# A change to a kernel

A Trainium2 kernel in raw Bass. Each change is traced through the code before it is run; then its result is given, and at the end why.

## The reference

~~~python
import numpy as np
import jax
import jax.numpy as jnp
def _softmax(x, axis=-1):
    return jax.nn.softmax(x, axis=axis)
def _gelu(x):
    return jax.nn.gelu(x, approximate=True)
def _silu(x):
    return jax.nn.silu(x)
def _sigmoid(x):
    return jax.nn.sigmoid(x)
def _layernorm(x, axis=-1, eps=1e-5):
    m = jnp.mean(x, axis=axis, keepdims=True)
    v = jnp.var(x, axis=axis, keepdims=True)
    return (x - m) / jnp.sqrt(v + eps)
def _scatter_add(tgt, idx, src, axis=0):
    return tgt.at[idx].add(src)
def _segment_sum(src, seg, n):
    return jax.ops.segment_sum(src, seg, n)
kernel_name = 'mk_adj_preln_d1_adj_256_335a5b'
def setup_inputs(seed: int = 0):
    np.random.seed(seed)
    _w = jnp.asarray
    def _rec_inputs():
        import jax
        import jax.numpy as jnp
        _gk = jax.random.key(seed)
        x = -0.000929 + 1 * jax.random.normal(jax.random.fold_in(_gk, 1), (8192, 256), jnp.float32)
        _a = jax.random.bernoulli(jax.random.fold_in(_gk, 2), 0.00390625, (8192, 8192))
        _a = jnp.logical_or(_a, jnp.eye(8192, dtype=bool))
        _af = _a.astype(jnp.float32)
        _af = _af * jax.random.uniform(jax.random.fold_in(_gk, 3), (8192, 8192), jnp.float32, 0.05, 1)
        adj = _af
        return x, adj
    x, adj = _rec_inputs()
    def _L0_gnn_setup():
        import jax, jax.numpy as jnp
        import numpy as np
        N = 4096
        IN = 256
        H = 8
        D = 32
        ALPHA = 0.2
        key = jax.random.key(seed)
        ks = jax.random.split(key, 9)
        xav = lambda k, sh: jax.random.normal(k, sh, jnp.float32) * np.float32(np.sqrt(2.0 / (sh[0] + sh[-1])))
        return {'x': jax.random.normal(ks[0], (N, IN), jnp.float32), 'adj_matrix': jax.random.uniform(ks[1], (N, N), jnp.float32), 'W': xav(ks[2], (H * D, IN)), 'We': xav(ks[3], (H, 1)), 'be': jnp.zeros((H,), jnp.float32), 'a_src': xav(ks[4], (H, D)), 'a_dst': xav(ks[5], (H, D)), 'Wr': xav(ks[6], (H * D, IN)), 'br': jnp.zeros((H * D,), jnp.float32)}
    _L0_gnn_all = _L0_gnn_setup()
    _L0_gnn_in = {k: v for k, v in _L0_gnn_all.items() if k in ('W', 'We', 'be', 'a_src', 'a_dst', 'Wr', 'br', )}
    del _L0_gnn_all
    return {
        "x": x,
        "adj": adj,
        "L0_gnn_W": _L0_gnn_in["W"],
        "L0_gnn_We": _L0_gnn_in["We"],
        "L0_gnn_be": _L0_gnn_in["be"],
        "L0_gnn_a_src": _L0_gnn_in["a_src"],
        "L0_gnn_a_dst": _L0_gnn_in["a_dst"],
        "L0_gnn_Wr": _L0_gnn_in["Wr"],
        "L0_gnn_br": _L0_gnn_in["br"],
    }
def reference(x, adj, L0_gnn_W, L0_gnn_We, L0_gnn_be, L0_gnn_a_src, L0_gnn_a_dst, L0_gnn_Wr, L0_gnn_br):
    import jax
    import jax.numpy as jnp
    def _L0_gnn_ref(x, adj_matrix, W, We, be, a_src, a_dst, Wr, br):
        import jax, jax.numpy as jnp
        import numpy as np
        N = 4096
        IN = 256
        H = 8
        D = 32
        ALPHA = 0.2
        n = x.shape[0]
        h = (x @ W.T).reshape(n, H, D)
        s_src = jnp.einsum('nhd,hd->nh', h, a_src)
        s_dst = jnp.einsum('nhd,hd->nh', h, a_dst)
        attn = s_src[:, None, :] + s_dst[None, :, :]
        attn = attn + adj_matrix[:, :, None] * We[:, 0] + be
        mask = (adj_matrix > 0)[:, :, None]
        attn = jnp.where(mask, attn, -jnp.inf)
        attn = jax.nn.leaky_relu(attn, ALPHA)
        attn = jax.nn.softmax(attn, axis=1)
        h_out = jnp.einsum('ijh,jhd->ihd', attn, h).reshape(n, H * D)
        return h_out + x @ Wr.T + br
    h = jnp.maximum(_layernorm(x, axis=-1), 0.0)
    x = x + _L0_gnn_ref(h, adj, L0_gnn_W, L0_gnn_We, L0_gnn_be, L0_gnn_a_src, L0_gnn_a_dst, L0_gnn_Wr, L0_gnn_br)
    return x
_drawn_inputs = setup_inputs
def setup_inputs(seed=0):
    import zlib
    import numpy as np
    out = dict(_drawn_inputs(seed))
    spreads = {'L0_gnn_be': (0.0, 0.8), 'L0_gnn_br': (0.0, 0.1)}
    factors = {'L0_gnn_We': 3.947, 'L0_gnn_a_src': 2.776}
    for name, (base, spread) in spreads.items():
        noise = np.random.default_rng([zlib.crc32(name.encode()), seed]).standard_normal(out[name].shape)
        drawn = base * np.exp(spread * noise) if base else spread * noise
        out[name] = jnp.asarray(drawn.astype(out[name].dtype))
    for name, factor in factors.items():
        out[name] = (out[name] * factor).astype(out[name].dtype)
    return out
~~~

## The kernel

This version passes the check below. Parts that the changes do not touch are left out, as marked.

~~~python
import concourse.bass as bass
from concourse import mybir
from contextlib import ExitStack
F32 = mybir.dt.float32
BF16 = mybir.dt.bfloat16
U32 = mybir.dt.uint32
I32 = mybir.dt.int32
ALU = mybir.AluOpType
ACT = mybir.ActivationFunctionType
AX = mybir.AxisListType
P = 128
ALPHA = 0.2
EPS = 1e-5
SEG = 256
SLOTS = 64
SHORT = 48
MID = 56
FIRM = 40
GS = 16
NG = SLOTS // GS
NS = SHORT // GS
SHARE = 12
ROWS = 2 * SHORT + SLOTS - SHORT
CODE = 8192
PAD = -3.0e38
FLOOR = -5.0e37
CHUNK = 64
MAIN, SLOW = 0, 1
def build(nc, x, adj, W, We, be, a_src, a_dst, Wr, br, out):
    N, IN = x.shape
    H, D = a_src.shape
    E = D + 1
    C = H * E
    CS = C + H
    T = N // P
    NSEG = N // SEG
    KC = IN // P
    HC = H // KC
    XQ = 4
    CNT = 512
    NCNT = N // CNT
    NCH = N // CHUNK
    h_rows = nc.dram_tensor("h_rows", (N, C), F32, kind="Internal").ap()
    ht_rows = nc.dram_tensor("ht_rows", (N, IN), F32, kind="Internal").ap()
    ctx = ExitStack()
    with ctx:
        def sb(name, shape, dt=F32):
            return ctx.enter_context(nc.sbuf_tensor(name, shape, dt))
        def ps(name, shape):
            return ctx.enter_context(nc.psum_tensor(name, shape, F32))
        def sem(name):
            return ctx.enter_context(nc.semaphore(name))
        ident = sb("ident", [P, P])
        ones = sb("ones", [1, P])
        br_row = sb("br_row", [1, IN])
# ... lines 56 to 61 left out
        used = [T * IN]
        def before(*shape):
            n = 1
            for k in shape:
                n *= k
            used[0] += n
            flat = gath[:, used[0] - n:used[0]]
            return flat.rearrange("p (a b) -> p a b", a=shape[0]) if len(shape) == 2 else flat
        w_nat, wr_nat = before(KC, IN), before(KC, IN)
        w_t = before(KC, CS)
        stats = before(T, 6)
        hn, h_t = before(2, IN), before(4, IN)
        h_row = before(4, C)
        mom, rstd, nmr = before(3, T), before(T), before(T)
        seg_i = before(NSEG, 8).bitcast(I32)
        be_row = before(H)
        adj_t = sb("adj_t", [P, 2, N])
        seg_base = sb("seg_base", [P, NSEG * 8])
        row_i = sb("row_i", [P, 1], I32)
        row_id = sb("row_id", [P, 1])
        top_v = sb("top_v", [P, NSEG * 8])
        top_j = sb("top_j", [P, NSEG * 8], U32)
        key_hi = sb("key_hi", [P, NSEG * 8], U32)
        key_lo = sb("key_lo", [P, NSEG * 8], U32)
        code = top_j
        col = key_lo[:, :].bitcast(F32)
        junk = key_hi[:, :].bitcast(F32)
        list_hi = sb("list_hi", [P, SLOTS], U32)
        list_lo = sb("list_lo", [P, SLOTS], U32)
        nb, vhi = key_hi[:, 0:SLOTS], key_hi[:, SLOTS:2 * SLOTS]
        own = key_lo[:, 0:SLOTS].bitcast(F32)
        pen = sb("pen", [P, 2, SLOTS])
        vlist = sb("vlist", [P, 2, SLOTS], U32)
        idx = sb("idx", [P, 2, SLOTS], U32)
        score0 = sb("score0", [P, 2, SLOTS * H])
        sgn = sb("sgn", [P, CNT], BF16)
# ... lines 98 to 110 left out
        gmax = sb("gmax", [P, H])
# ... lines 112 to 114 left out
        x_tile = sb("x_tile", [P, 2, IN])
        ht_in = sb("ht_in", [P, 2, IN])
        o_buf = sb("o_buf", [P, 2, IN])
# ... lines 118 to 120 left out
        p_b = [ps(f"p_b{i}", [P, IN]) for i in range(2)]
# ... lines 122 to 124 left out
        cells = gath[:, :].rearrange("p (a e) -> p a e", e=E)
        def row(b, s):
            return b * SHORT + s if s < SHORT else SHORT + s
# ... lines 128 to 135 left out
        norm_ok = sem("norm_ok")
        hn_ok = sem("hn_ok")
        tr_ok = sem("tr_ok")
        ht_ok = sem("ht_ok")
        mm_ok = sem("mm_ok")
        hrow_ok = sem("hrow_ok")
        h_st = [sem(f"h_st{i}") for i in range(2)]
        ht_st = [sem(f"ht_st{i}") for i in range(2)]
        base_ok = sem("base_ok")
        adj_in = [sem(f"adj_in{i}") for i in range(2)]
        segs_done = sem("segs_done")
        count_ok = sem("count_ok")
        kept_ok = sem("kept_ok")
# ... lines 149 to 151 left out
        rows_in = [[sem(f"rows_in{b}_{g}") for g in range(NG)] for b in range(2)]
        z_ok = sem("z_ok")
        p_ok = sem("p_ok")
        w_ok = sem("w_ok")
        sum_ok = sem("sum_ok")
# ... lines 157 to 160 left out
        x_ld = [sem(f"x_ld{i}") for i in range(2)]
# ... lines 162 to 167 left out
        sl_x = sem("sl_x")
# ... lines 169 to 177 left out
        passed = {k: sem(f"passed_{k}") for k in ("sp", "pool", "act", "dve", "pe")}
        def wait_reg(eng, name, sm, value):
            eng.wait_ge(sm, value)
            eng.sem_inc(passed[name], 1)
        block = ctx.enter_context(nc.Block())
        @block.sync
        def _(sp):
# ... lines 185 to 194 left out
            sp.dma_start(adj_t[:, 0, :], adj[0:P, :]).then_inc(adj_in[0], 16)
            xt = x.rearrange("(t p) c -> p t c", p=P)
            for q in range(XQ):
                a, b = q * T // XQ, (q + 1) * T // XQ
                sp.dma_start(x_sb[:, a:b, :], xt[:, a:b, :]).then_inc(x_in[q], 16)
            sp.dma_start(adj_t[:, 1, :], adj[P:2 * P, :]).then_inc(adj_in[1], 16)
            with sp.Fori(0, T // 4) as i:
                for q in range(2):
                    pair = bass.ds((4 * i + 2 * q) * P, 2 * P)
                    wait_reg(sp, "sp", ht_ok, 4 * i + 2 * q + 4)
                    sp.dma_start(ht_rows[pair, :].rearrange("(k p) c -> p k c", p=P),
                                 h_t[:, 2 * q:2 * q + 2, :]).then_inc(ht_st[q], 16)
                    wait_reg(sp, "sp", hrow_ok, 4 * i + 2 * q + 4)
                    sp.dma_start(h_rows[pair, :].rearrange("(k p) c -> p k c", p=P),
                                 h_row[:, 2 * q:2 * q + 2, :]).then_inc(h_st[q], 16)
            for q in range(2):
                sp.wait_ge(ht_st[q], 16 * (T // 4) + 16)
            def load_x(t, b):
                wait_reg(sp, "sp", o_ok, t + 1)
                sp.dma_start(x_tile[:, b, :], x[bass.ds(t * P, P), :]).then_inc(x_ld[b], 16)
                sp.dma_start(ht_in[:, b, :], ht_rows[bass.ds(t * P, P), :]).then_inc(ht_ld[b], 16)
            def load_adj(t, b):
                wait_reg(sp, "sp", segs_done, t + 1)
                wait_reg(sp, "sp", count_ok, t + 1)
                sp.dma_start(adj_t[:, b, :], adj[bass.ds((t + 2) * P, P), :]).then_inc(adj_in[b], 16)
            def store_o(t, b):
                wait_reg(sp, "sp", o_ok, t + 3)
                sp.dma_start(out[bass.ds(t * P, P), :], o_buf[:, b, :]).then_inc(o_st[b], 16)
            load_x(0, 0)
            load_adj(0, 0)
# ... lines 225 to 240 left out
            with sp.If(flagged > 0):
                with sp.Fori(0, T) as t:
                    flag = sp.value_load(todo[0:1, t, 0:1], min_val=0, max_val=1)
                    nth = sp.value_load(todo[0:1, t, 1:2], min_val=0, max_val=T)
                    with sp.If(flag > 0):
                        wait_reg(sp, "sp", sl_free, nth * NCH + 1)
                        sp.dma_start(x_tile[:, 0, :], x[bass.ds(t * P, P), :]).then_inc(sl_x, 16)
                        sp.dma_start(ht_in[:, 0, :], ht_rows[bass.ds(t * P, P), :]).then_inc(sl_ht, 16)
                        with sp.Fori(0, NCH) as i:
                            wait_reg(sp, "sp", sl_free, nth * NCH + i + 1)
                            sp.dma_start(slots[:, 0:CHUNK, :],
                                         h_rows[bass.ds(i * CHUNK, CHUNK), :].partition_broadcast(P)).then_inc(sl_h, 16)
                            sp.dma_start(v_in, adj[bass.ds(t * P, P), bass.ds(i * CHUNK, CHUNK)]).then_inc(sl_v, 16)
                        wait_reg(sp, "sp", sl_o, nth + 1)
                        sp.dma_start(out[bass.ds(t * P, P), :], o_buf[:, 0, :]).then_inc(sl_st, 16)
                        wait_reg(sp, "sp", sl_st, 16 * nth + 32)
        @block.gpsimd
        def _(pool):
            nc.gpsimd.memset(ident[:, :], 0.0).then_inc(base_ok, 1)
            nc.gpsimd.memset(ones[:, :], 1.0).then_inc(consts, 1)
            nc.gpsimd.iota(seg_i[:, :, :], [[SEG, NSEG], [0, 8]], base=CODE, channel_multiplier=0).then_inc(base_ok, 1)
            nc.gpsimd.iota(row_i[:, :], [[0, 1]], base=0, channel_multiplier=1).then_inc(base_ok, 1)
            pool.wait_ge(base_ok, 3)
            nc.gpsimd.affine_select(out=ident[:, :], in_=ident[:, :], compare_op=ALU.not_equal, fill=1.0,
                                    base=0, pattern=[[-1, P]], channel_multiplier=1).then_inc(consts, 1)
            nc.gpsimd.memset(gath[:, used[0]:ROWS * C], 0.0).then_inc(consts, 1)
            for b in range(2):
                pool.wait_ge(h_st[b], 16 * (T // 4) + 16)
                pool.wait_ge(ht_st[b], 16 * (T // 4) + 16)
            def gather(b, s):
                pool.indirect_dma_start(slots[:, row(b, s), :], None, h_rows[:, :],
                                        bass.IndirectOffsetOnAxis(ap=idx[:, b, s:s + 1], axis=0)
                                        ).then_inc(rows_in[b][s // GS], 16)
            def gather_tile(t, b):
                wait_reg(pool, "pool", list_ok, t + 1)
                longest = pool.value_load(plan[0:1, b, 0:1], min_val=0, max_val=SLOTS)
                for s in range(SLOTS):
                    if s < FIRM:
                        if s % GS == 0:
                            wait_reg(pool, "pool", sum_ok, NG * t + s // GS + 1)
                        gather(b, s)
                    else:
                        with pool.If(longest > s):
                            if s % GS == 0:
                                wait_reg(pool, "pool", sum_ok, NG * t + 2 * NG)
                            gather(b, s)
            with pool.Fori(0, T // 2) as i:
# ... lines 288 to 290 left out
        def _(act):
            def count(t, b, loads):
                wait_reg(act, "act", adj_in[b], loads)
                wait_reg(act, "act", kept_ok, t + 1)
                for q in range(NCNT):
                    act.drain()
                    nc.scalar.activation(sgn[:, :], adj_t[:, b, q * CNT:(q + 1) * CNT], ACT.Relu)
                    act.drain()
                    last = nc.scalar.activation(sgn[:, :], sgn[:, :], ACT.Sign,
                                                accum_out=npos[:, b, q:q + 1])
                last.then_inc(count_ok, 1)
# ... lines 302 to 305 left out
            def norm(t, b):
                wait_reg(act, "act", tr_ok, t + 1)
                nc.scalar.activation(hn[:, b, :], x_sb[:, t, :], ACT.Relu, scale=rstd[:, bass.ds(t, 1)],
                                     bias=nmr[:, bass.ds(t, 1)]).then_inc(hn_ok, 1)
            def evacuate(t, b, i):
                wait_reg(act, "act", mm_ok, t + 3)
                if b % 2 == 0:
                    wait_reg(act, "act", h_st[b // 2], 16 * i + 16)
                nc.scalar.activation(s_src[:, t, :], p_a[b % 2][:, C:CS], ACT.Copy)
                nc.scalar.activation(h_row[:, b, :], p_a[b % 2][:, 0:C], ACT.Copy).then_inc(hrow_ok, 1)
# ... lines 316 to 325 left out
            def score_edges(t, b):
                wait_reg(act, "act", v_ok, t + 1)
                s0 = score0[:, b, :].rearrange("p (s h) -> p s h", h=H)
                for h in range(H):
                    last = nc.scalar.activation(s0[:, :, h], vlist[:, b, :].bitcast(F32), ACT.Identity,
                                                scale=we_row[:, h:h + 1], bias=s_src[:, t, h:h + 1])
                last.then_inc(score0_ok, 1)
            def exps(t, b):
                wait_reg(act, "act", z_ok, t + 1)
                wait_reg(act, "act", sum_ok, NG * t + 2 * NG)
                nc.scalar.activation(cells[:, b * SHORT * H:(b + 1) * SHORT * H, D], z[:, 0:SHORT * H], ACT.Exp)
                nc.scalar.activation(cells[:, 2 * SHORT * H:, D], z[:, SHORT * H:], ACT.Exp).then_inc(p_ok, 1)
                act.drain()
                for a in range(row(b, SHORT - SHARE) * H, row(b, SHORT - 1) * H + H):
                    last = nc.scalar.activation(cells[:, a, 0:D], cells[:, a, 0:D], ACT.Copy, scale=cells[:, a, D:E])
                last.then_inc(a_ok, 1)
            act.wait_ge(src_ok, 1)
            act.wait_ge(consts, 3)
# ... lines 344 to 355 left out
            with act.If(flagged > 0):
                with act.Fori(0, T) as t:
                    flag = act.value_load(todo[0:1, t, 0:1], min_val=0, max_val=1)
                    nth = act.value_load(todo[0:1, t, 1:2], min_val=0, max_val=T)
                    with act.If(flag > 0):
                        with act.Fori(0, NCH) as i:
                            wait_reg(act, "act", sl_z, nth * NCH + i + 1)
                            nc.scalar.activation(cells[:, 0:CHUNK * H, D], score0[:, 0, :], ACT.Exp)
                            nc.scalar.activation(corr[:, :], dmax[:, :], ACT.Exp).then_inc(sl_p, 1)
        @block.tensor
        def _(pe):
            def turn(t):
                wait_reg(pe, "pe", kept_ok, t + 3)
                nc.tensor.transpose(p_st[0:1, 0:P], kept[:, 0:1], ident[:, :])
                nc.tensor.transpose(p_st[0:1, P:2 * P], kept[:, 1:2], ident[:, :]).then_inc(worst_tr, 1)
            pe.wait_ge(consts, 2)
            pe.wait_ge(w_in, 16 * (5 + 2 * KC))
            n = 0
            for nat in (w_nat, wr_nat):
                for c in range(KC):
                    for k in range(KC):
                        if n >= 2:
                            pe.wait_ge(wtr_used, n - 1)
                        nc.tensor.transpose(p_tr[n % 2][:, 0:P], nat[:, c, k * P:(k + 1) * P],
                                            ident[:, :]).then_inc(wtr_ok, 1)
                        n += 1
            pe.wait_ge(diag_ok, 1)
# ... lines 383 to 389 left out
            def tr(t, b):
                wait_reg(pe, "pe", hn_ok, t + 1)
                wait_reg(pe, "pe", ht_ok, t + 1)
                for k in range(KC):
                    last = nc.tensor.transpose(p_tr[b][:, k * P:(k + 1) * P], hn[:, b, k * P:(k + 1) * P], ident[:, :])
                last.then_inc(tr_ok, 1)
            def project(t, b):
                wait_reg(pe, "pe", ht_ok, t + 3)
                wait_reg(pe, "pe", hrow_ok, t + 1)
                for k in range(KC):
                    last = nc.tensor.matmul(p_a[b % 2][:, :], h_t[:, b, k * P:(k + 1) * P], w_t[:, k, :],
                                            start=(k == 0), stop=(k == KC - 1))
                last.then_inc(mm_ok, 1)
# ... lines 403 to 411 left out
            def part(t, b, g, stop, n, size=GS):
                wait_reg(pe, "pe", w_ok, NG * t + g + 1)
                if g == NS - 1:
                    wait_reg(pe, "pe", a_ok, t + 1)
                for s in range(g * GS, g * GS + size):
                    last = nc.tensor.matmul(p_a[b][:, 0:C], ident[:, :], slots[:, row(b, s), :],
                                            start=(s == 0), stop=(stop and s == g * GS + size - 1))
                last.then_inc(sum_ok, n)
            def residual(b):
                for k in range(KC):
                    nc.tensor.matmul(p_b[b][:, :], ht_in[:, b, k * P:(k + 1) * P], wr_t[:, k, :],
                                     start=(k == 0), stop=False)
                return nc.tensor.matmul(p_b[b][:, :], ones[0:1, :], br_row[0:1, :], start=False, stop=True)
            def sums(t, b, i):
                wait_reg(pe, "pe", list_ok, t + 1)
                longest = pe.value_load(plan[0:1, b, 0:1], min_val=0, max_val=SLOTS)
                wait_reg(pe, "pe", o_ok, t + 1)
                wait_reg(pe, "pe", ht_ld[b], 16 * i + 16)
                residual(b)
                for g in range(NS - 1):
                    part(t, b, g, False, 1)
                with pe.If(longest > SHORT):
                    part(t, b, NS - 1, False, 1)
                    with pe.If(longest > MID):
                        part(t, b, NS, True, 1)
                    with pe.Else():
                        part(t, b, NS, True, 1, MID - SHORT)
                with pe.Else():
                    part(t, b, NS - 1, True, 1 + NG - NS)
            with pe.Fori(0, T // 2 - 1) as i:
                for b in range(2):
# ... lines 443 to 448 left out
            flagged = pe.value_load(total[0:1, 0:1], min_val=0, max_val=T)
            with pe.If(flagged > 0):
                with pe.Fori(0, T) as t:
                    flag = pe.value_load(todo[0:1, t, 0:1], min_val=0, max_val=1)
                    nth = pe.value_load(todo[0:1, t, 1:2], min_val=0, max_val=T)
                    with pe.If(flag > 0):
                        wait_reg(pe, "pe", sl_ht, 16 * nth + 16)
                        residual(0).then_inc(sl_res, 1)
                        with pe.Fori(0, NCH) as i:
                            wait_reg(pe, "pe", sl_p, nth * NCH + i + 1)
                            wait_reg(pe, "pe", sl_w, nth * NCH + i + 1)
                            for s in range(CHUNK):
                                last = nc.tensor.matmul(p_a[0][:, 0:C], ident[:, :], slots[:, s, :],
                                                        start=(s == 0), stop=(s == CHUNK - 1))
                            last.then_inc(sl_sum, 1)
        @block.vector
        def _(v):
            V = nc.vector
            def bc(ap, shape, axis):
                return ap.unsqueeze(axis).broadcast_to(shape)
            for sm, n in ((tr_ok, 2), (ht_ok, 2), (mm_ok, 2), (hrow_ok, 2), (kept_ok, 2),
                          (o_ok, 2), (sum_ok, 2 * NG), (sl_free, 1), (sl_st, 16),
                          *((st, 16) for st in (*h_st, *ht_st, *o_st))):
                v.sem_inc(sm, n)
            V.memset(a_diag[:, :, :], 0.0)
            V.memset(cum[:, :, :], 0.0)
            V.memset(z[:, :], 0.0)
            V.memset(ords[:, :], 0.0)
            v.wait_ge(w_in, 16 * (5 + 2 * KC))
            v.drain()
            for n in range(2):
                for c in range(KC):
                    for q in range(HC):
                        r = slice(q * D, (q + 1) * D)
# ... lines 483 to 496 left out
                        n += 1
            for k in range(KC):
                v.wait_ge(wtr_ok, n + k + 1)
                V.tensor_copy(w_t[:, k, C:CS], p_b[k][:, 0:H])
                V.tensor_copy(heads[:, k, :, D], p_b[k][:, H:2 * H]).then_inc(wtr_used, 1)
            v.wait_ge(base_ok, 3)
            V.tensor_copy(seg_base[:, :], seg_i[:, :, :].rearrange("p n k -> p (n k)"))
            V.tensor_copy(row_id[:, :], row_i[:, :])
            def f(ap):
                return ap.bitcast(F32)
            def pack(t, b, loads):
                wait_reg(v, "dve", adj_in[b], loads)
                for n in range(NSEG):
                    V.max(top_v[:, 8 * n:8 * n + 8], adj_t[:, b, n * SEG:(n + 1) * SEG])
                v.drain()
                for n in range(NSEG):
                    last = V.max_index(top_j[:, 8 * n:8 * n + 8], top_v[:, 8 * n:8 * n + 8],
                                       adj_t[:, b, n * SEG:(n + 1) * SEG])
                last.then_inc(segs_done, 1)
                v.drain()
                V.tensor_tensor(col, top_j[:, :], seg_base[:, :], ALU.add)
                V.tensor_scalar(junk, top_v[:, :], 0.0, 0.0, ALU.is_gt, ALU.add, accum_out=kept[:, 0:1])
                V.tensor_scalar(top_v[:, :], top_v[:, :], 0.0, None, ALU.max)
                v.drain()
                V.scalar_tensor_tensor(code[:, :], top_v[:, :], 0.0, col, ALU.is_gt, ALU.mult)
                v.drain()
                V.tensor_scalar(key_hi[:, :], code[:, :], 16, None, ALU.logical_shift_left)
                v.drain()
                bits = top_v[:, :].bitcast(U32)
                V.scalar_tensor_tensor(key_lo[:, :], bits, 0xFFFF, key_hi[:, :], ALU.bitwise_and, ALU.bitwise_or)
                v.drain()
                V.scalar_tensor_tensor(key_hi[:, :], bits, 16, key_hi[:, :], ALU.logical_shift_right, ALU.bitwise_or)
                v.drain()
                def largest(r, extra=()):
                    s = slice(8 * r, 8 * r + 8)
                    for lst, key in ((list_hi, key_hi), (list_lo, key_lo)):
                        V.max(f(lst[:, s]), f(key[:, :]))
                    for step in extra:
                        step()
                def strike(r, extra=()):
                    s = slice(8 * r, 8 * r + 8)
                    for lst, key in ((list_hi, key_hi), (list_lo, key_lo)):
                        V.match_replace(f(key[:, :]), f(lst[:, s]), f(key[:, :]), 0.0)
                    for step in extra:
                        step()
                def rank(r, between=(), after=()):
                    largest(r, between)
                    v.drain()
                    strike(r, after)
                    v.drain()
                def counted_row():
                    wait_reg(v, "dve", count_ok, t + 1)
                    V.tensor_reduce(kept[:, 1:2], npos[:, b, :], axis=AX.X, op=ALU.add)
                def lost():
                    V.tensor_tensor(kept[:, 1:2], kept[:, 1:2], kept[:, 0:1], ALU.not_equal)
                def flag_row():
                    V.scalar_tensor_tensor(kept[:, 1:2], kept[:, 0:1], float(SLOTS), kept[:, 1:2],
                                           ALU.is_gt, ALU.max).then_inc(kept_ok, 1)
                def longest_row():
                    wait_reg(v, "dve", worst_tr, t + 1)
                    V.tensor_reduce(worst[:, :], p_st[0:1, :].rearrange("p (a q) -> p a q", q=P), axis=AX.X, op=ALU.max)
                def flag_tile():
                    V.tensor_copy(flags[0:1, bass.ds(t, 1)], worst[:, 1:2])
                    V.tensor_scalar(cut[:, 0:1], worst[:, 0:1], float(SLOTS), None, ALU.min)
                def parts_over():
                    for n, g in enumerate((NS - 1, NS)):
                        V.tensor_scalar(cut[:, n + 1:n + 2], cut[:, 0:1], float(-GS * g),
                                        FIRM % GS if n == 0 else 0.0, ALU.add, ALU.max)
                def parts_count():
                    V.tensor_scalar(cut[:, 1:], cut[:, 1:], float(GS), 16.0, ALU.min, ALU.mult)
                def counted():
                    V.tensor_tensor(cum[:, b, 1:], cum[:, b, 1:], cut[:, 1:], ALU.add)
                    V.tensor_copy(cum[:, b, 0:1], cut[:, 0:1])
                def make_plan():
                    V.tensor_copy(plan[:, b, :], cum[:, b, :]).then_inc(plan_self, 1)
# ... lines 572 to 578 left out
                largest(last)
                wait_reg(v, "dve", plan_self, t + 1)
                longest = v.value_load(plan[0:1, b, 0:1], min_val=0, max_val=SLOTS)
                v.drain()
                with v.If(longest > SHORT):
# ... lines 584 to 591 left out
                    with v.Else():
                        V.memset(list_hi[:, MID:], 0)
                        V.memset(list_lo[:, MID:], 0)
                with v.Else():
                    V.memset(list_hi[:, SHORT:], 0)
                    V.memset(list_lo[:, SHORT:], 0)
                v.drain()
                V.tensor_scalar(vhi, list_hi[:, :], 0xFFFF, 16, ALU.bitwise_and, ALU.logical_shift_left)
                V.tensor_scalar(nb, list_hi[:, :], 16, CODE - 1, ALU.logical_shift_right, ALU.bitwise_and)
                V.tensor_scalar(own, f(list_hi[:, :]), 0.0, row_id[:, 0:1], ALU.is_equal, ALU.mult)
                V.tensor_scalar(pen[:, b, :], f(list_hi[:, :]), 0.0, PAD, ALU.is_equal, ALU.mult)
                v.drain()
                V.scalar_tensor_tensor(vlist[:, b, :], list_lo[:, :], 0xFFFF, vhi,
                                       ALU.bitwise_and, ALU.bitwise_or).then_inc(v_ok, 1)
                V.tensor_tensor(idx[:, b, :], nb, own, ALU.add).then_inc(list_ok, 1)
                V.tensor_scalar(row_id[:, :], row_id[:, :], float(P), None, ALU.add)
            v.drain()
            pack(0, 0, 16)
            for q in range(XQ):
                v.wait_ge(x_in[q], 16)
                with v.Fori(q * T // XQ, (q + 1) * T // XQ) as t:
                    V.bn_stats(stats[:, t, :], x_sb[:, t, :])
            v.drain()
            V.tensor_tensor(mom[:, 0, :], stats[:, :, 1], stats[:, :, 4], ALU.add)
            V.tensor_tensor(mom[:, 1, :], stats[:, :, 2], stats[:, :, 5], ALU.add)
            V.tensor_tensor(mom[:, 2, :], stats[:, :, 1], stats[:, :, 4], ALU.subtract)
            v.drain()
            V.tensor_tensor(mom[:, 2, :], mom[:, 2, :], mom[:, 2, :], ALU.mult)
            V.tensor_scalar(mom[:, 0, :], mom[:, 0, :], 0.5, None, ALU.mult)
            V.tensor_scalar(mom[:, 1, :], mom[:, 1, :], 1.0 / IN, EPS, ALU.mult, ALU.add)
            v.drain()
            V.scalar_tensor_tensor(mom[:, 1, :], mom[:, 2, :], 0.25, mom[:, 1, :], ALU.mult, ALU.add).then_inc(var_ok, 1)
            v.wait_ge(std_ok, 1)
            V.reciprocal(rstd[:, :], rstd[:, :])
            v.drain()
            V.scalar_tensor_tensor(nmr[:, :], mom[:, 0, :], -1.0, rstd[:, :], ALU.mult, ALU.mult).then_inc(norm_ok, 1)
            with v.Fori(0, T // 4) as i:
                for b in range(4):
                    wait_reg(v, "dve", tr_ok, 4 * i + b + 3)
                    if b % 2 == 0:
                        wait_reg(v, "dve", ht_st[b // 2], 16 * i + 16)
                    V.tensor_copy(h_t[:, b, :], p_tr[b % 2][:, :]).then_inc(ht_ok, 1)
            def score(t, b, n):
                zz = z[:, 0:n * H]
                z3 = zz.rearrange("p (s h) -> p s h", h=H)
                for s0, s1 in ((0, SHORT), (SHORT, n))[:1 + (n > SHORT)]:
                    V.tensor_tensor(z[:, s0 * H:s1 * H], score0[:, b, s0 * H:s1 * H],
                                    cells[:, row(b, s0) * H:row(b, s1 - 1) * H + H, D], ALU.add)
                v.drain()
                V.tensor_tensor(z3, z3, bc(pen[:, b, 0:n], [P, n, H], 2), ALU.add)
                v.drain()
                V.scalar_tensor_tensor(zz, zz, ALPHA, zz, ALU.mult, ALU.max)
                v.drain()
                V.tensor_reduce(gmax[:, :], zz.rearrange("p (s h) -> p h s", h=H), axis=AX.X, op=ALU.max)
                v.drain()
                V.tensor_scalar(gmax[:, :], gmax[:, :], FLOOR, None, ALU.max)
                v.drain()
                V.tensor_tensor(z3, z3, bc(gmax[:, :], [P, n, H], 1), ALU.subtract).then_inc(z_ok, 1)
            def weigh(b, g, n=GS, parts=1):
                a = slice(row(b, g * GS) * H, row(b, g * GS) * H + n * H)
                V.tensor_tensor(cells[:, a, 0:D], cells[:, a, 0:D],
                                cells[:, a, D:E].broadcast_to([P, n * H, D]), ALU.mult).then_inc(w_ok, parts)
            def planned(b):
                return [v.value_load(plan[0:1, b, n:n + 1], min_val=lo, max_val=hi) for n, lo, hi in
                        ((0, 0, SLOTS), (1, 16, 16 * GS * T), (2, 0, 16 * GS * T))]
            def attend(t, b, i, prev, regs):
                longest, upto_a, upto_b = regs
                wait_reg(v, "dve", score0_ok, t + 1)
                for g in range(NS - 1):
                    wait_reg(v, "dve", rows_in[b][g], (i + 1) * 16 * GS)
                wait_reg(v, "dve", rows_in[b][NS - 1], upto_a)
                with v.If(longest > SHORT):
                    wait_reg(v, "dve", rows_in[b][NS], upto_b)
                    with v.If(longest > MID):
                        score(t, b, SLOTS)
# ... lines 667 to 670 left out
                if prev is not None:
                    settle(*prev)
                wait_reg(v, "dve", p_ok, t + 1)
                for g in range(NS - 1):
                    weigh(b, g)
                with v.If(longest > SHORT):
                    weigh(b, NS - 1, GS - SHARE)
                    with v.If(longest > MID):
                        weigh(b, NS)
                    with v.Else():
                        weigh(b, NS, MID - SHORT)
                with v.Else():
                    weigh(b, NS - 1, GS - SHARE, 1 + NG - NS)
            def settle(t, b, i):
                wait_reg(v, "dve", sum_ok, NG * t + 3 * NG)
                wait_reg(v, "dve", x_ld[b], 16 * i + 16)
                wait_reg(v, "dve", o_st[b], 16 * i + 16)
                finish(b, p_a[b][:, 0:C], o_ok)
            def finish(b, sums, ready):
                a3 = sums.rearrange("p (h e) -> p h e", e=E)
                V.reciprocal(rden[:, :], a3[:, :, D])
                V.tensor_tensor(x_tile[:, b, :], x_tile[:, b, :], p_b[b][:, :], ALU.add)
                v.drain()
                V.tensor_tensor(o_buf[:, b, :].rearrange("p (h d) -> p h d", d=D), a3[:, :, 0:D],
                                bc(rden[:, :], [P, H, D], 2), ALU.mult)
                v.drain()
                V.tensor_tensor(o_buf[:, b, :], o_buf[:, b, :], x_tile[:, b, :], ALU.add).then_inc(ready, 1)
            v.wait_ge(hrow_ok, T + 2)
            V.tensor_tensor(s_src[:, :, :], s_src[:, :, :], bc(be_row[:, :], [P, T, H], 1), ALU.add).then_inc(src_ok, 1)
            v.wait_ge(consts, 3)
            regs = planned(0)
            pack(1, 1, 16)
            attend(0, 0, 0, None, regs)
            with v.Fori(0, T // 2 - 1) as i:
                regs = planned(1)
# ... lines 706 to 721 left out
            with v.If(flagged > 0):
                with v.Fori(0, T) as t:
                    flag = v.value_load(todo[0:1, t, 0:1], min_val=0, max_val=1)
                    nth = v.value_load(todo[0:1, t, 1:2], min_val=0, max_val=T)
                    with v.If(flag > 0):
                        V.memset(m[:, 0, :], FLOOR)
                        V.memset(acc, 0.0)
                        with v.Fori(0, NCH) as i:
# ... lines 730 to 732 left out
                            a3 = acc.rearrange("p (h e) -> p h e", e=E)
                            wait_reg(v, "dve", sl_v, 16 * n + 16)
                            V.tensor_tensor(s0, bc(v_in, s3, 2), bc(we_row[:, :], s3, 1), ALU.mult)
                            V.tensor_scalar(pen[:, 0, :], v_in, 0.0, PAD, ALU.is_le, ALU.mult)
                            v.drain()
                            V.tensor_tensor(s0, s0, s_src[:, bass.ds(t, 1), :].broadcast_to(s3), ALU.add)
                            wait_reg(v, "dve", sl_h, 16 * n + 16)
                            v.drain()
                            V.tensor_tensor(score0[:, 0, :], score0[:, 0, :], cells[:, 0:CHUNK * H, D], ALU.add)
# ... lines 742 to 752 left out
                            V.tensor_copy(m[:, 0, :], m[:, 1, :])
                            V.tensor_tensor(s0, s0, bc(m[:, 1, :], s3, 1), ALU.subtract).then_inc(sl_z, 1)
                            wait_reg(v, "dve", sl_p, n + 1)
                            V.tensor_tensor(cells[:, 0:CHUNK * H, 0:D], cells[:, 0:CHUNK * H, 0:D],
                                            cells[:, 0:CHUNK * H, D:E].broadcast_to([P, CHUNK * H, D]), ALU.mult).then_inc(sl_w, 1)
                            V.tensor_tensor(a3, a3, bc(corr[:, :], [P, H, E], 2), ALU.mult)
                            wait_reg(v, "dve", sl_sum, n + 1)
                            v.drain()
                            V.tensor_tensor(acc, acc, p_a[0][:, 0:C], ALU.add).then_inc(sl_free, 1)
                        v.drain()
                        wait_reg(v, "dve", sl_x, 16 * nth + 16)
                        wait_reg(v, "dve", sl_res, nth + 1)
                        wait_reg(v, "dve", sl_st, 16 * nth + 16)
                        finish(0, acc, sl_o)
                        v.drain()
_INS = ["x", "adj", "L0_gnn_W", "L0_gnn_We", "L0_gnn_be", "L0_gnn_a_src", "L0_gnn_a_dst", "L0_gnn_Wr", "L0_gnn_br"]
def kernel(**inputs):
# ... lines 770 to 772 left out
    from concourse.bass_utils import run_bass_kernel_spmd as _run
    nc = _bacc.Bacc("TRN2", target_bir_lowering=False, num_devices=1)
    arrays, args = {}, []
    for name in _INS:
        a = _np.ascontiguousarray(inputs[name])
        arrays[f"in_{name}_dram"] = a
        args.append(nc.dram_tensor(f"in_{name}_dram", a.shape, _mybir.dt.from_np(a.dtype), kind="ExternalInput").ap())
    args.append(nc.dram_tensor("out_0_dram", inputs["x"].shape, _mybir.dt.float32, kind="ExternalOutput").ap())
# ... lines 781 to 784 left out
~~~

## The check

Each version is built for the chip and then run in the instruction-level simulator with its race detector on. The run must end, and the outputs must be finite and agree with the reference within bounds. A version can fail by a data race, a semaphore race, a deadlock, NaN or inf, wrong values, a read of memory that it has not written, or a refusal by the build. The simulator fills memory that was never written with NaN and refuses most reads of bytes that still belong to an earlier tile. The race detector takes semaphore waits and drains, with what follows from them, as order. Queue order serves between TensorE's matmuls and transposes, except in the row-tile case below; on another engine it does not order a compute instruction's write after an earlier compute instruction's read, whatever the distance. It also counts as data races, when nothing orders them, two engines on one PSUM bank and 32-partition quadrant, reads included; two matmuls from different row tiles of one tiling mode into one bank and quadrant; and two Pool instructions in which different Q7 cores both read or both write the same 16 partitions, the cores being counted from each operand's start partition. A wait on an engine's compute instruction covers its earlier compute instructions. Most reads of SBUF or PSUM bytes last written under another tensor's name are refused, padding included.

## Change 1, to the kernel above

~~~diff
--- before.py
+++ after.py
@@ -40,7 +40,7 @@
     CNT = 512
     NCNT = N // CNT
     NCH = N // CHUNK
-    h_rows = nc.dram_tensor("h_rows", (N, C), F32, kind="Internal").ap()
+    h_rows = nc.dram_tensor("h_rows", (N + P, C), F32, kind="Internal").ap()
     ht_rows = nc.dram_tensor("ht_rows", (N, IN), F32, kind="Internal").ap()
     ctx = ExitStack()
     with ctx:
@@ -73,10 +73,10 @@
         hn, h_t = before(2, IN), before(4, IN)
         h_row = before(4, C)
         mom, rstd, nmr = before(3, T), before(T), before(T)
-        seg_i = before(NSEG, 8).bitcast(I32)
+        seg_i = before(NSEG, 8).bitcast(U32)
         be_row = before(H)
         adj_t = sb("adj_t", [P, 2, N])
-        seg_base = sb("seg_base", [P, NSEG * 8])
+        seg_base = sb("seg_base", [P, NSEG * 8], U32)
         row_i = sb("row_i", [P, 1], I32)
         row_id = sb("row_id", [P, 1])
         top_v = sb("top_v", [P, NSEG * 8])
@@ -84,7 +84,6 @@
         key_hi = sb("key_hi", [P, NSEG * 8], U32)
         key_lo = sb("key_lo", [P, NSEG * 8], U32)
         code = top_j
-        col = key_lo[:, :].bitcast(F32)
         junk = key_hi[:, :].bitcast(F32)
         list_hi = sb("list_hi", [P, SLOTS], U32)
         list_lo = sb("list_lo", [P, SLOTS], U32)
@@ -139,6 +138,8 @@
         ht_ok = sem("ht_ok")
         mm_ok = sem("mm_ok")
         hrow_ok = sem("hrow_ok")
+        pad_ok = sem("pad_ok")
+        pad_st = sem("pad_st")
         h_st = [sem(f"h_st{i}") for i in range(2)]
         ht_st = [sem(f"ht_st{i}") for i in range(2)]
         base_ok = sem("base_ok")
@@ -198,6 +199,8 @@
                 a, b = q * T // XQ, (q + 1) * T // XQ
                 sp.dma_start(x_sb[:, a:b, :], xt[:, a:b, :]).then_inc(x_in[q], 16)
             sp.dma_start(adj_t[:, 1, :], adj[P:2 * P, :]).then_inc(adj_in[1], 16)
+            sp.wait_ge(pad_ok, 1)
+            sp.dma_start(h_rows[N:N + P, :], z[:, 0:C]).then_inc(pad_st, 16)
             with sp.Fori(0, T // 4) as i:
                 for q in range(2):
                     pair = bass.ds((4 * i + 2 * q) * P, 2 * P)
@@ -259,11 +262,12 @@
             nc.gpsimd.memset(ident[:, :], 0.0).then_inc(base_ok, 1)
             nc.gpsimd.memset(ones[:, :], 1.0).then_inc(consts, 1)
             nc.gpsimd.iota(seg_i[:, :, :], [[SEG, NSEG], [0, 8]], base=CODE, channel_multiplier=0).then_inc(base_ok, 1)
-            nc.gpsimd.iota(row_i[:, :], [[0, 1]], base=0, channel_multiplier=1).then_inc(base_ok, 1)
+            nc.gpsimd.iota(row_i[:, :], [[0, 1]], base=N, channel_multiplier=1).then_inc(base_ok, 1)
             pool.wait_ge(base_ok, 3)
             nc.gpsimd.affine_select(out=ident[:, :], in_=ident[:, :], compare_op=ALU.not_equal, fill=1.0,
                                     base=0, pattern=[[-1, P]], channel_multiplier=1).then_inc(consts, 1)
             nc.gpsimd.memset(gath[:, used[0]:ROWS * C], 0.0).then_inc(consts, 1)
+            pool.wait_ge(pad_st, 16)
             for b in range(2):
                 pool.wait_ge(h_st[b], 16 * (T // 4) + 16)
                 pool.wait_ge(ht_st[b], 16 * (T // 4) + 16)
@@ -333,8 +337,8 @@
             def exps(t, b):
                 wait_reg(act, "act", z_ok, t + 1)
                 wait_reg(act, "act", sum_ok, NG * t + 2 * NG)
-                nc.scalar.activation(cells[:, b * SHORT * H:(b + 1) * SHORT * H, D], z[:, 0:SHORT * H], ACT.Exp)
-                nc.scalar.activation(cells[:, 2 * SHORT * H:, D], z[:, SHORT * H:], ACT.Exp).then_inc(p_ok, 1)
+                nc.scalar.activation(cells[:, b * SHORT * H:(b + 1) * SHORT * H, D], z[:, 0:SHORT * H], ACT.Exp, scale=-1.0)
+                nc.scalar.activation(cells[:, 2 * SHORT * H:, D], z[:, SHORT * H:], ACT.Exp, scale=-1.0).then_inc(p_ok, 1)
                 act.drain()
                 for a in range(row(b, SHORT - SHARE) * H, row(b, SHORT - 1) * H + H):
                     last = nc.scalar.activation(cells[:, a, 0:D], cells[:, a, 0:D], ACT.Copy, scale=cells[:, a, D:E])
@@ -418,14 +422,16 @@
                                             start=(s == 0), stop=(stop and s == g * GS + size - 1))
                 last.then_inc(sum_ok, n)
             def residual(b):
+                nc.tensor.matmul(p_b[b][:, :], ident[:, :], x_tile[:, b, :], start=True, stop=False)
                 for k in range(KC):
                     nc.tensor.matmul(p_b[b][:, :], ht_in[:, b, k * P:(k + 1) * P], wr_t[:, k, :],
-                                     start=(k == 0), stop=False)
+                                     start=False, stop=False)
                 return nc.tensor.matmul(p_b[b][:, :], ones[0:1, :], br_row[0:1, :], start=False, stop=True)
             def sums(t, b, i):
                 wait_reg(pe, "pe", list_ok, t + 1)
                 longest = pe.value_load(plan[0:1, b, 0:1], min_val=0, max_val=SLOTS)
                 wait_reg(pe, "pe", o_ok, t + 1)
+                wait_reg(pe, "pe", x_ld[b], 16 * i + 16)
                 wait_reg(pe, "pe", ht_ld[b], 16 * i + 16)
                 residual(b)
                 for g in range(NS - 1):
@@ -452,6 +458,7 @@
                     flag = pe.value_load(todo[0:1, t, 0:1], min_val=0, max_val=1)
                     nth = pe.value_load(todo[0:1, t, 1:2], min_val=0, max_val=T)
                     with pe.If(flag > 0):
+                        wait_reg(pe, "pe", sl_x, 16 * nth + 16)
                         wait_reg(pe, "pe", sl_ht, 16 * nth + 16)
                         residual(0).then_inc(sl_res, 1)
                         with pe.Fori(0, NCH) as i:
@@ -473,6 +480,8 @@
             V.memset(a_diag[:, :, :], 0.0)
             V.memset(cum[:, :, :], 0.0)
             V.memset(z[:, :], 0.0)
+            v.drain()
+            V.memset(z[:, 0:C].rearrange("p (h e) -> p h e", e=E)[:, :, D], PAD).then_inc(pad_ok, 1)
             V.memset(ords[:, :], 0.0)
             v.wait_ge(w_in, 16 * (5 + 2 * KC))
             v.drain()
@@ -500,7 +509,7 @@
                 V.tensor_copy(w_t[:, k, C:CS], p_b[k][:, 0:H])
                 V.tensor_copy(heads[:, k, :, D], p_b[k][:, H:2 * H]).then_inc(wtr_used, 1)
             v.wait_ge(base_ok, 3)
-            V.tensor_copy(seg_base[:, :], seg_i[:, :, :].rearrange("p n k -> p (n k)"))
+            V.tensor_scalar(seg_base[:, :], seg_i[:, :, :].rearrange("p n k -> p (n k)"), 16, None, ALU.logical_shift_left)
             V.tensor_copy(row_id[:, :], row_i[:, :])
             def f(ap):
                 return ap.bitcast(F32)
@@ -514,18 +523,15 @@
                                        adj_t[:, b, n * SEG:(n + 1) * SEG])
                 last.then_inc(segs_done, 1)
                 v.drain()
-                V.tensor_tensor(col, top_j[:, :], seg_base[:, :], ALU.add)
+                V.scalar_tensor_tensor(code[:, :], top_j[:, :], 16, seg_base[:, :], ALU.logical_shift_left, ALU.bitwise_or)
                 V.tensor_scalar(junk, top_v[:, :], 0.0, 0.0, ALU.is_gt, ALU.add, accum_out=kept[:, 0:1])
                 V.tensor_scalar(top_v[:, :], top_v[:, :], 0.0, None, ALU.max)
                 v.drain()
-                V.scalar_tensor_tensor(code[:, :], top_v[:, :], 0.0, col, ALU.is_gt, ALU.mult)
-                v.drain()
-                V.tensor_scalar(key_hi[:, :], code[:, :], 16, None, ALU.logical_shift_left)
+                V.scalar_tensor_tensor(f(code[:, :]), top_v[:, :], 0.0, f(code[:, :]), ALU.is_gt, ALU.mult)
                 v.drain()
                 bits = top_v[:, :].bitcast(U32)
-                V.scalar_tensor_tensor(key_lo[:, :], bits, 0xFFFF, key_hi[:, :], ALU.bitwise_and, ALU.bitwise_or)
-                v.drain()
-                V.scalar_tensor_tensor(key_hi[:, :], bits, 16, key_hi[:, :], ALU.logical_shift_right, ALU.bitwise_or)
+                V.scalar_tensor_tensor(key_lo[:, :], bits, 0xFFFF, code[:, :], ALU.bitwise_and, ALU.bitwise_or)
+                V.scalar_tensor_tensor(key_hi[:, :], bits, 16, code[:, :], ALU.logical_shift_right, ALU.bitwise_or)
                 v.drain()
                 def largest(r, extra=()):
                     s = slice(8 * r, 8 * r + 8)
@@ -599,12 +605,11 @@
                 V.tensor_scalar(vhi, list_hi[:, :], 0xFFFF, 16, ALU.bitwise_and, ALU.logical_shift_left)
                 V.tensor_scalar(nb, list_hi[:, :], 16, CODE - 1, ALU.logical_shift_right, ALU.bitwise_and)
                 V.tensor_scalar(own, f(list_hi[:, :]), 0.0, row_id[:, 0:1], ALU.is_equal, ALU.mult)
-                V.tensor_scalar(pen[:, b, :], f(list_hi[:, :]), 0.0, PAD, ALU.is_equal, ALU.mult)
+                V.tensor_scalar(pen[:, b, FIRM:], f(list_hi[:, FIRM:]), 0.0, PAD, ALU.is_equal, ALU.mult)
                 v.drain()
                 V.scalar_tensor_tensor(vlist[:, b, :], list_lo[:, :], 0xFFFF, vhi,
                                        ALU.bitwise_and, ALU.bitwise_or).then_inc(v_ok, 1)
                 V.tensor_tensor(idx[:, b, :], nb, own, ALU.add).then_inc(list_ok, 1)
-                V.tensor_scalar(row_id[:, :], row_id[:, :], float(P), None, ALU.add)
             v.drain()
             pack(0, 0, 16)
             for q in range(XQ):
@@ -638,15 +643,13 @@
                     V.tensor_tensor(z[:, s0 * H:s1 * H], score0[:, b, s0 * H:s1 * H],
                                     cells[:, row(b, s0) * H:row(b, s1 - 1) * H + H, D], ALU.add)
                 v.drain()
-                V.tensor_tensor(z3, z3, bc(pen[:, b, 0:n], [P, n, H], 2), ALU.add)
+                V.tensor_tensor(z3[:, FIRM:, :], z3[:, FIRM:, :], bc(pen[:, b, FIRM:n], [P, n - FIRM, H], 2), ALU.add)
                 v.drain()
                 V.scalar_tensor_tensor(zz, zz, ALPHA, zz, ALU.mult, ALU.max)
                 v.drain()
                 V.tensor_reduce(gmax[:, :], zz.rearrange("p (s h) -> p h s", h=H), axis=AX.X, op=ALU.max)
                 v.drain()
-                V.tensor_scalar(gmax[:, :], gmax[:, :], FLOOR, None, ALU.max)
-                v.drain()
-                V.tensor_tensor(z3, z3, bc(gmax[:, :], [P, n, H], 1), ALU.subtract).then_inc(z_ok, 1)
+                V.scalar_tensor_tensor(z3, bc(gmax[:, :], [P, n, H], 1), FLOOR, z3, ALU.max, ALU.subtract).then_inc(z_ok, 1)
             def weigh(b, g, n=GS, parts=1):
                 a = slice(row(b, g * GS) * H, row(b, g * GS) * H + n * H)
                 V.tensor_tensor(cells[:, a, 0:D], cells[:, a, 0:D],
@@ -683,18 +686,16 @@
                     weigh(b, NS - 1, GS - SHARE, 1 + NG - NS)
             def settle(t, b, i):
                 wait_reg(v, "dve", sum_ok, NG * t + 3 * NG)
-                wait_reg(v, "dve", x_ld[b], 16 * i + 16)
                 wait_reg(v, "dve", o_st[b], 16 * i + 16)
                 finish(b, p_a[b][:, 0:C], o_ok)
             def finish(b, sums, ready):
                 a3 = sums.rearrange("p (h e) -> p h e", e=E)
                 V.reciprocal(rden[:, :], a3[:, :, D])
-                V.tensor_tensor(x_tile[:, b, :], x_tile[:, b, :], p_b[b][:, :], ALU.add)
                 v.drain()
                 V.tensor_tensor(o_buf[:, b, :].rearrange("p (h d) -> p h d", d=D), a3[:, :, 0:D],
                                 bc(rden[:, :], [P, H, D], 2), ALU.mult)
                 v.drain()
-                V.tensor_tensor(o_buf[:, b, :], o_buf[:, b, :], x_tile[:, b, :], ALU.add).then_inc(ready, 1)
+                V.tensor_tensor(o_buf[:, b, :], o_buf[:, b, :], p_b[b][:, :], ALU.add).then_inc(ready, 1)
             v.wait_ge(hrow_ok, T + 2)
             V.tensor_tensor(s_src[:, :, :], s_src[:, :, :], bc(be_row[:, :], [P, T, H], 1), ALU.add).then_inc(src_ok, 1)
             v.wait_ge(consts, 3)
@@ -760,7 +761,6 @@
                             v.drain()
                             V.tensor_tensor(acc, acc, p_a[0][:, 0:C], ALU.add).then_inc(sl_free, 1)
                         v.drain()
-                        wait_reg(v, "dve", sl_x, 16 * nth + 16)
                         wait_reg(v, "dve", sl_res, nth + 1)
                         wait_reg(v, "dve", sl_st, 16 * nth + 16)
                         finish(0, acc, sl_o)
~~~

### Trace

1. The hunks, in order.
- `h_rows` grows to `(N + P, C)`.
- `seg_i` and `seg_base` become U32; `col` goes.
- Semaphores `pad_ok` and `pad_st` are new.
- SP stores `z[:, 0:C]` into `h_rows[N:N + P, :]`.
- `row_i` starts at N; Pool waits for `pad_st`.
- `exps` uses `scale=-1.0`.
- `residual` adds an identity matmul of `x_tile` into `p_b`; PE waits for `x_ld` and `sl_x`.
- DVE puts PAD into column D of each head in `z`.
- `seg_base` is pre-shifted and the key building is shortened.
- `pen` is written and added only from FIRM=40; `row_id` no longer advances.
- `score` folds the floor and subtraction together; `finish` and `settle` lose the `x_tile` add and its waits.

2. Sizes: N=8192, H=8, D=32, E=33, C=264, T=64, NSEG=32. `z` is used through SLOTS*H=512 columns, so `z[:, 0:C]` fits. Its last D column is 263. The strided memset makes every pad row eight groups of 32 zeros and one PAD. A drain separates it from the full memset, and its increment of `pad_ok` also covers that memset.

3. Could `score` overwrite `z` while the pad store still reads it? Pool waits for `pad_st` at 16 before the first gather. The gathers raise `rows_in`, and DVE waits for `rows_in` before calling `score`. The chain orders the write after the read. The same wait orders the DRAM pad write before the gather reads. `pad_ok` needs only early memsets and a drain on DVE, with no wait before them, so SP cannot block on a cycle there.

4. Indices: an empty slot has `list_hi`=0, so `nb`=0 and `own`=8192+p. The largest index is 8319, and `h_rows` has 8320 rows. Removing the `row_id` increment matches the fixed pad rows. The fp32 values are exact, being far below 2^24.

5. Keys: `seg_i` runs from 8192 to 8192+31*256=16128. Shifted by 16 that ends at 0x3F000000, and `top_j<<16` stays under 0x01000000, so OR equals the old add. Seen as fp32, the codes 0x20000000 to 0x3FFF0000 are positive normal numbers, so multiplying by 1 or 0 preserves or clears the bits. The low half is zero, which the two ORs with value bits need. `code` aliases `top_j`, and a drain follows `max_index`. The next write of `code` comes after another drain. `key_lo` and `key_hi` both read `code` and `bits` and write different buffers, so the removed drain guarded a dependency that is gone. `junk` wrote `key_hi` two drains earlier.

6. Sign of the softmax argument: the new instruction gives max(gmax, FLOOR) - z, and Exp with scale -1 gives exp(z - max). The untouched tail starts at 0, giving 1 as before, and only unused cells receive it. The slow path computes its own difference into `score0` and its Exp lines are unchanged.

7. `residual`: the identity matmul has `start=True`, the others `start=False`, into one `p_b[b]`. That is one group whose first matmul clears the bits, which is the accumulation rule on the Trainium skill's PSUM page. PE waits `x_ld[b]` at 16*i+16: 16 at i=0, 176 at i=10, 512 at i=31. SP reloads `x_tile` for tile t after `o_ok` t+1. That count includes `finish` of tile t-2, which waited for later PE sums, so PE's read is covered. The slow path has PE wait for `sl_x` at 16*nth+16, while SP waits for the prior output store before another tile. `finish` adds SBUF `o_buf` to one PSUM operand `p_b`, a legal pair. Its last instruction raises `o_ok`, protecting `p_b` from the next residual. The removed DVE waits have counterparts on PE.

8. Pads below FIRM: slots 0 to 39 are always gathered. A pad slot has cell D = PAD = -3.0e38, and `score0` is a small finite number, so z is about -3.0e38. Leaky scaling makes it -6e37; FLOOR is -5e37, and Exp gives 0. Without `pen` this is correct and finite.

9. Pads from FIRM on: is the penalty counted twice? `gather` runs for slot s whenever `longest > s`, where `longest` is the largest count in the tile. A row with fewer neighbours has `list_hi`=0 there, so the slot gathers its pad row, with D = PAD. The line `V.tensor_scalar(pen[:, b, FIRM:], f(list_hi[:, FIRM:]), 0.0, PAD, ALU.is_equal, ALU.mult)` also makes pen = PAD for it. `score` first forms `score0 + cells D`, about -3.0e38, then adds `pen`: -6.0e38. The fp32 limit is about 3.4e38 in magnitude, so z becomes -inf.

10. Does the data reach it? A row has about 8192/256=32 neighbours plus the diagonal, with deviation near 5.7. Over 128 rows the largest is around 47, so `longest > 40` holds in practically every tile. An ordinary row of 33 is empty at slot 40. Tile 0 meets this at its first `score`, in the instruction over `z3[:, FIRM:, :]`.

11. Onward: -inf times 0.2, max with -inf, remains -inf. `gmax` stays finite from real neighbours, since the diagonal is always present. The last instruction gives +inf, and Exp of -inf is 0 by the Trainium skill's ScalarE activation page. The weight would be 0 and the output finite and right. No inf minus inf occurs, so there is no NaN. The infinity is therefore confined to `z`, yet it arises on the way. The old code added PAD to a finite score, never to another PAD.

12. Ungathered slots from FIRM on hold old finite cells; `pen` alone masks them to about -3e38, so those are fine. The overflow belongs only to gathered pads.

13. Weighing: orders, indices, keys and the moved residual all close. The remaining fault is the doubled PAD, met on every schedule in tile 0. Whether it counts rests on an intermediate infinity being stopped; the final outputs would agree if it were let through. The forecast is a stop on inf in `z`, with a substantial chance of passing.

Verdict before the run: it produces NaN or inf (chance of passing: 39 in 100).

### Result

The version produced NaN or inf.

~~~text
NonfiniteError: z has 5720 nonfinite elements, 11.637369791666668%
~~~

## Trying a fix

Steps 9 and 10 found this fault: PAD from the pad row plus PAD from `pen` is -6.0e38. The 5720 elements are 715 slots times H=8, and 11.637 per cent makes the total 49152 = 128 * 384, the SHORT * H columns of `zz`. Shrinking the `pen` term keeps both masks.

~~~diff
--- before.py
+++ after.py
@@ -606,5 +606,5 @@
                 V.tensor_scalar(nb, list_hi[:, :], 16, CODE - 1, ALU.logical_shift_right, ALU.bitwise_and)
                 V.tensor_scalar(own, f(list_hi[:, :]), 0.0, row_id[:, 0:1], ALU.is_equal, ALU.mult)
-                V.tensor_scalar(pen[:, b, FIRM:], f(list_hi[:, FIRM:]), 0.0, PAD, ALU.is_equal, ALU.mult)
+                V.tensor_scalar(pen[:, b, FIRM:], f(list_hi[:, FIRM:]), 0.0, 0.1 * PAD, ALU.is_equal, ALU.mult)
                 v.drain()
                 V.scalar_tensor_tensor(vlist[:, b, :], list_lo[:, :], 0xFFFF, vhi,
~~~

A gathered pad now sums to -3.3e38, inside the fp32 limit of about 3.4e38. An ungathered empty slot gets -3.0e37, or -6.0e36 after ALPHA, and Exp still gives 0 because the diagonal keeps `gmax` an ordinary score. That value lies above FLOOR, which would matter only for a row without neighbours. The slow path keeps its own PAD. No wait changes; a race or build fault hidden behind this early stop is the remaining risk. Chance of passing: 87 in 100.

The patched version passed the check.

The run confirms that the smaller `pen` term removes the infinity and that, on the paths it executed, the check met no further fault in the change; the patched version was not run on a chip. This is a cure: both masks stay and no order is added. It gives up one margin: an ungathered empty slot now reaches -6.0e36, above FLOOR, so that slot relies on the self edge. Reducing the PAD written into `z` for the pad rows instead would also make the sum finite; that was not run.

## Why change 1 failed

The rule is that of fp32 range: two masks that may fall on one slot must have a finite sum, and each alone must still vanish in Exp against the row's maximum. It comes from the arithmetic of the code's constants. Before the change a gathered empty slot fetched a real row, whose score cell is an ordinary number, so `pen` was the only PAD in its sum.

On a chip, likely only the checker objects (not run): the self edge in the reference keeps `gmax` finite, no inf minus inf arises, and the Trainium skill's ScalarE page gives exp(-Inf)=0.

The trace in hindsight. The forecast was right. Step 9 decided it: "-6.0e38. The fp32 limit is about 3.4e38". The result settles step 13's doubt whether an intermediate infinity is stopped: it is. It also bears on step 10. If the reporting instruction is the full-width leaky step over `zz`, its view of 48 slots means that `longest` was at most 48; the Exp over `z[:, 0:SHORT * H]` in `exps` has the same width whatever `longest` is. 715 pairs at no more than 128 per slot need at least 6 gathered slots, so it was at least 46, which fits "around 47". The message names no tile, so "Tile 0" stays likely. Step 12 fits too: ungathered empty slots receive one mask only, and the patched version passes with that mask at a tenth of PAD. Step 11's harmless passage of the infinity through Exp is not run. `attend` is partly left out: its calls of `score` for at most 56 slots are inferred from the printed branches, and the bound of 48 rests on them. The doubled mask itself needs only the printed `gather_tile`, `pen` and `score` lines.

To carry over. When a sentinel is moved into gathered padding data while an additive mask still covers some of the same slots, add the two sentinels together and compare the sum with fp32's limit; then recheck the floor against a single sentinel after the leaky factor.
